# A change to a kernel

A Trainium2 kernel in raw Bass. Each change is traced through the code before it is run; then its result is given, and at the end why.

## The inputs

From the reference program:

~~~python
kernel_name = 'mk_gnn_preln_d1_gnn_r32_480b9d'
_drawn_inputs = setup_inputs
def setup_inputs(seed: int=0):
    np.random.seed(seed)
    _w = jnp.asarray
    def _rec_inputs():
        import jax
        import jax.numpy as jnp
        _gk = jax.random.key(seed)
        x = -0.000202 + 1 * jax.random.normal(jax.random.fold_in(_gk, 1), (50000, 128), jnp.float32)
        src = jax.random.randint(jax.random.fold_in(_gk, 2), (50000,), 0, 50000, jnp.int32)
        dst = jax.random.randint(jax.random.fold_in(_gk, 3), (50000,), 0, 50000, jnp.int32)
        _o = jnp.argsort(dst, stable=True)
        src = src[_o]
        dst = dst[_o]
        edge_type_32 = jax.random.randint(jax.random.fold_in(_gk, 12), (50000,), 0, 32, jnp.int32)
        edge_weight1 = jax.random.uniform(jax.random.fold_in(_gk, 13), (50000, 1), jnp.float32, 0.0, 0.999998)
        return (x, src, dst, edge_type_32, edge_weight1)
    x, src, dst, edge_type_32, edge_weight1 = _rec_inputs()
    def _L0_gnn_setup():
        import jax, jax.numpy as jnp
        import numpy as np
        N, E, D, F, R, B = (50000, 50000, 128, 128, 32, 8)
        key = jax.random.key(seed)
        ks = jax.random.split(key, 9)
        h = jax.random.normal(ks[0], (N, D), dtype=jnp.float32)
        src = jax.random.randint(ks[1], (E,), 0, N, dtype=jnp.int32)
        dst = jax.random.randint(ks[2], (E,), 0, N, dtype=jnp.int32)
        etype = jax.random.randint(ks[3], (E,), 0, R, dtype=jnp.int32)
        norm = jax.random.uniform(ks[4], (E, 1), dtype=jnp.float32)
        weight = jax.random.normal(ks[5], (B, D, F), dtype=jnp.float32) * (2.0 / (D + F)) ** 0.5
        w_comp = jax.random.normal(ks[6], (R, B), dtype=jnp.float32) * (2.0 / (R + B)) ** 0.5
        loop_weight = jax.random.normal(ks[7], (D, F), dtype=jnp.float32) * (2.0 / (D + F)) ** 0.5
        h_bias = jnp.zeros((F,), dtype=jnp.float32)
        return {'h': h, 'src': src, 'dst': dst, 'etype': etype, 'norm': norm, 'weight': weight, 'w_comp': w_comp, 'loop_weight': loop_weight, 'h_bias': h_bias}
    _L0_gnn_all = _L0_gnn_setup()
    _L0_gnn_in = {k: v for k, v in _L0_gnn_all.items() if k in ('weight', 'w_comp', 'loop_weight', 'h_bias')}
    del _L0_gnn_all
    return {'x': x, 'src': src, 'dst': dst, 'edge_type_32': edge_type_32, 'edge_weight1': edge_weight1, 'L0_gnn_weight': _L0_gnn_in['weight'], 'L0_gnn_w_comp': _L0_gnn_in['w_comp'], 'L0_gnn_loop_weight': _L0_gnn_in['loop_weight'], 'L0_gnn_h_bias': _L0_gnn_in['h_bias']}
def setup_inputs(seed=0):
    import zlib
    import numpy as np
    out = dict(_drawn_inputs(seed))
    spreads = {'L0_gnn_h_bias': (0.0, 0.1)}
    factors = {}
    for name, (base, spread) in spreads.items():
        noise = np.random.default_rng([zlib.crc32(name.encode()), seed]).standard_normal(out[name].shape)
        drawn = base * np.exp(spread * noise) if base else spread * noise
        out[name] = jnp.asarray(drawn.astype(out[name].dtype))
    for name, factor in factors.items():
        out[name] = (out[name] * factor).astype(out[name].dtype)
    return out
~~~

## The kernel

This version passes the check below. Parts that the changes do not touch are left out, as marked.

~~~python
from contextlib import ExitStack
import numpy as np
import concourse.bass as bass
from concourse import mybir
ALU = mybir.AluOpType
ACT = mybir.ActivationFunctionType
F32 = mybir.dt.float32
BF16 = mybir.dt.bfloat16
F16 = mybir.dt.float16
I32 = mybir.dt.int32
AX_X = mybir.AxisListType.X
P = 128
G = 4
# ... lines 14 to 25 stand in the diff
PREP_STEPS = 14
PICK_STEP = PREP + EARLY * PREP_STEPS
# ... lines 28 to 33 stand in the diff
    for g in range(first, count):
        step(g, g // ring, g % ring)
def hold(eng, passed):
# ... lines 37 to 43 left out
def is_before(g, n):
    return isinstance(g, int) and g < n
def tiles_of(edges):
# ... lines 47 to 53 stand in the diff
    EP = NT * P
    B = weight.shape[0]
    R = mix_weight.shape[0] // G
    F = loop_weight.shape[1]
# ... lines 58 to 74 stand in the diff
    with ctx:
        def sb(name, shape, dt=F32):
            return ctx.enter_context(nc.sbuf_tensor(name, shape, dt))
        def psum(name, shape, dt=F32):
            return ctx.enter_context(nc.psum_tensor(name, shape, dt))
        def sem(name):
            return ctx.enter_context(nc.semaphore(name))
        iota_i = sb("iota_i", [P, P], I32)
        part_i = sb("part_i", [P, 1], I32)
        iota_n = sb("iota_n", [P, P])
        part_f = sb("part_f", [P, 1])
# ... lines 86 to 90 left out
        win_i = sb("win_i", [P, BINS], I32)
        win_off = sb("win_off", [P, BINS])
        w_all = sb("w_all", [P, B, F])
        w_loop = sb("w_loop", [P, F])
        w_mix = sb("w_mix", [P, G * B])
        src_all = sb("src_all", [P, NT], I32)
        type_bc = sb("type_bc", [P, 2, TYPES, P], I32)
        kind_i = sb("kind_i", [P, 1], I32)
        kind_f = sb("kind_f", [P, 1])
        norm_all = sb("norm_all", [P, NT])
        dst_i = sb("dst_i", [P, NT], I32)
        dst_f = sb("dst_f", [P, NT])
# ... lines 103 to 109 stand in the diff
        signs = sb("signs", [P, SPAN, NT], BF16)
        below_sum = sb("below_sum", [P, SPAN])
        in_bin = sb("in_bin", [P, SPAN])
        bin_n = sb("bin_n", [P, BINS])
        bin_count = sb("bin_count", [P, SPAN, BINS], F16)
        bad16 = sb("bad16", [P, 1], F16)
        ones16 = sb("ones16", [P, 1], F16)
        falls = sb("falls", [P, NT])
        bad = sb("bad", [P, 4])
        hist = sb("hist", [1, BINS + 1])
        ones_row = sb("ones_row", [1, BINS])
        upto = sb("upto", [1, BINS])
# ... lines 122 to 128 stand in the diff
        mode_i = sb("mode_i", [1, 1], I32)
        xg = sb("xg", [P, RING, G, D])
        stats = sb("stats", [P, RING, DV, 6])
# ... lines 132 to 137 left out
        idx = sb("idx", [P, RING, G], I32)
# ... lines 139 to 142 left out
        z = sb("z", [P, RING, 3, F])
        u = sb("u", [P, RING, F])
        sum_a = sb("sum_a", [P, RING, F])
        sum_b = sb("sum_b", [P, RING, F])
        msg = sb("msg", [P, RING, G, C])
        xw = sb("xw", [P, LRING, G, D])
        nstats = sb("nstats", [P, NRING, G, 6])
        nmv = sb("nmv", [P, NRING, G, 2])
        nstd = sb("nstd", [P, NRING, G])
        nrstd = sb("nrstd", [P, NRING, G])
# ... lines 153 to 161 stand in the diff
        ccur = sb("ccur", [P, C])
        cdst = sb("cdst", [P, P])
        ceq = sb("ceq", [P, P])
        cwork = sb("cwork", [P, P])
        cc = sb("cc", [P, 8])
        cidx = sb("cidx", [P, 1], I32)
        y_ps = [psum(f"y_ps{r}", [P, B, F]) for r in range(RING)]
        hT_ps = psum("hT_ps", [P, G, P])
        mix_ps = psum("mix_ps", [P, 512])
        free_first, free_next = (NT - 3) % RING, (NT - 2) % RING
        win_ps = [y_ps[free_first][:, 0:G, :], y_ps[free_first][:, G:2 * G, :],
                  y_ps[free_next][:, 0:G, :], y_ps[free_next][:, G:2 * G, :]]
        hwT_ps = [hT_ps[:, :, :], mix_ps[:, :].rearrange("p (t e) -> p t e", t=G)]
        s_iotas = sem("s_iotas")
        passed = {e: sem(f"passed_{e}") for e in ("sp", "pool", "dve")}
        s_step = sem("s_step")
# ... lines 178 to 184 left out
        s_weights = sem("s_weights")
        s_loop = sem("s_loop")
        s_share = sem("s_share")
# ... lines 188 to 193 stand in the diff
        s_start = sem("s_start")
        s_table = sem("s_table")
        s_idx = sem("s_idx")
# ... lines 197 to 205 left out
        s_mix = sem("s_mix")
        s_relu = sem("s_relu")
        s_mix_ps = sem("s_mix_ps")
# ... lines 209 to 219 left out
        s_stored = [sem(f"s_stored{q}") for q in range(RING)]
        c_zero = sem("c_zero")
        c_zero_st = sem("c_zero_st")
        c_load = sem("c_load")
# ... lines 224 to 230 left out
        c_own = sem("c_own")
# ... lines 232 to 235 left out
        n_x = [sem(f"n_x{q}") for q in range(LRING)]
        n_seg = [sem(f"n_seg{q}") for q in range(LRING)]
# ... lines 238 to 250 left out
        X_WIN = x[0:(NW - 1) * P, :].rearrange("(w p) d -> p w d", p=P)
        OUT_WIN = out[0:(NW - 1) * P, :].rearrange("(w p) d -> p w d", p=P)
        LAST_FULL = NW - 1 - (NGW - 1) * G
        block = ctx.enter_context(nc.Block())
        @block.sync
        def _(sp):
            def load_types(c):
                if c >= 2:
                    sp.wait_ge(s_hot, (c - 1) * TYPES)
                groups = min(TYPES, NG - c * TYPES)
                for j in range(G):
                    sp.dma_start(type_bc[R * j:R * j + R, c % 2, 0:groups, :],
                                 type_rows[j:j + 1, c * TYPES:c * TYPES + groups, :].to_broadcast([R, groups, P])
                                 ).then_inc(s_types[c % 2], 16)
            sp.dma_start(src_all[:, 0:FIRST], src[:, 0:FIRST]).then_inc(s_src_first, 16)
            sp.dma_start(src_all[:, FIRST:NT], src[:, FIRST:NT]).then_inc(s_src, 16)
# ... lines 267 to 276 stand in the diff
                if g == 1:
# ... lines 278 to 297 stand in the diff
                if g == MODE_STORE:
# ... lines 299 to 306 stand in the diff
            sp.wait_ge(s_table, 16)
            compact = sp.value_load(mode, min_val=0, max_val=1)
# ... lines 309 to 320 stand in the diff
                for q in range(LRING):
                    sp.wait_ge(n_seg[q], 16 * G)
                    load_windows(q, q, row_tab, c_reload)
            def store_results(g, q, full=G, last=0):
                r = q % NRING
                sp.wait_ge(n_res, g + 1)
                if full:
                    sp.dma_start(OUT_WIN[:, bass.ds(g * G, full), :], res[:, r, 0:full, :]).then_inc(n_out[r], 16)
                if last:
                    sp.dma_start(out[(NW - 1) * P:N, :], res[0:last, r, full, :]).then_inc(n_out[r], 16)
            def reload_windows(g, n, q, full=G, last=0):
                store_results(g - LRING, q)
                load_windows(g, q, row_tab, n_seg[q], full, last)
            sweep(sp, NGW - 1, reload_windows, LRING, LRING, LRING)
            last_g = NGW - 1
            reload_windows(last_g, last_g // LRING, last_g % LRING, LAST_FULL, LAST)
            for g in range(NGW - LRING, last_g):
                store_results(g, g % NRING)
            store_results(last_g, last_g % NRING, LAST_FULL, LAST)
            for r in range(NRING):
                sp.wait_ge(n_out[r], 16 * (len(range(r, NGW, NRING)) + (r == last_g % NRING and LAST_FULL > 0)))
        @block.gpsimd
        def _(pool):
            nc.gpsimd.iota(iota_i[:, :], [[1, P]], base=0, channel_multiplier=0).then_inc(s_iotas, 1)
            nc.gpsimd.iota(part_i[:, :], [[0, 1]], base=0, channel_multiplier=1).then_inc(s_iotas, 1)
            nc.gpsimd.iota(win_i[:, :], [[P, BINS]], base=0, channel_multiplier=0).then_inc(s_iotas, 1)
            pool.wait_ge(s_src_first, 16)
            def add_pair(t, r):
                pool.wait_ge(s_z, t + 1)
                nc.gpsimd.tensor_tensor(u[:, r, :], z[:, r, 0, :], z[:, r, 1, :], ALU.add).then_inc(s_u, 1)
            def dst_column(g, n, q):
                if not is_before(g, RING):
                    pool.wait_ge(s_stored[q], n * 16)
                nc.gpsimd.tensor_copy(msg[:, q, :, F:C], dst_c[:, bass.ds(g * G, G)].unsqueeze(2)).then_inc(s_dst_col, 1)
            def gains(g, q):
# ... lines 356 to 359 left out
                    pool.wait_ge(s_mix, g - (RING - 1))
                nc.gpsimd.tensor_tensor(gain[:, q, :], norm_all[:, bass.ds(g * G, G)], rstd[:, q, :],
                                        ALU.mult).then_inc(s_gain, 1)
# ... lines 363 to 370 stand in the diff
                for w in range(EARLY):
                    if g == PREP + w * PREP_STEPS - 4:
                        ask_x(w)
                    if g == PICK_STEP - 7 + w:
                        pool.wait_ge(n_seg[w], 16 * G)
                        relative(w, 0, w, n_rel)
            def gathers(g, n, q):
                if not beyond(g, NG):
# ... lines 379 to 382 left out
                    nc.gpsimd.tensor_copy(idx[:, q, :], src_all[:, bass.ds(g * G, G)]).then_inc(s_idx, 1)
# ... lines 384 to 388 left out
                for j in range(G):
                    if g == 2 and j == G - 1:
                        add_pair(0, 0)
                    if not beyond(g, NG):
                        nc.gpsimd.indirect_dma_start(
                            xg[:, q, j, :], None, x, bass.IndirectOffsetOnAxis(ap=idx[:, q, j:j + 1], axis=0)
# ... lines 395 to 406 left out
            sweep(pool, NG, gathers)
            gathers(NG, NG // RING, NG % RING)
            for g in range(EARLY, EARLY + 2):
                ask_x(g)
            gathers(NG + 1, (NG + 1) // RING, (NG + 1) % RING)
            for g in range(EARLY + 2, LRING):
                ask_x(g)
            pool.wait_ge(s_table, 16)
            compact = pool.value_load(mode, min_val=0, max_val=1)
# ... lines 416 to 422 stand in the diff
                    nc.gpsimd.indirect_dma_start(
                        ccur[:, :], None, msgs, bass.IndirectOffsetOnAxis(ap=cidx[:, :], axis=0)).then_inc(c_cur, 16)
                    pool.wait_ge(c_new, t + 1)
                    hold(pool, passed["pool"])
                    nc.gpsimd.indirect_dma_start(
                        msgs, bass.IndirectOffsetOnAxis(ap=cidx[:, :], axis=0), ccur[:, :], None).then_inc(c_st, 16)
                    pool.wait_ge(c_st, t * 16 + 16)
                pool.wait_ge(c_reload, LRING * G * 16)
                pool.wait_ge(n_pick, PICKED)
                for g in range(EARLY):
                    relative(g, 0, g, c_rel)
                pool.wait_ge(c_pick, PICKED)
            def load_x(g, n, q, full=G, last=0):
                pool.wait_ge(n_res, g - LRING + 1)
                if full:
                    pool.dma_start(xw[:, q, 0:full, :], X_WIN[:, bass.ds(g * G, full), :]).then_inc(n_x[q], 16)
                if last:
                    pool.dma_start(xw[0:last, q, full, :], x[(NW - 1) * P:N, :]).then_inc(n_x[q], 16)
                window_relative(g - LAG, round_before(n, q, LAG, LRING), (q - LAG) % LRING)
            LAG = 3
            def window_relative(g, n, q, windows=G):
                pool.wait_ge(n_seg[q], n * (16 * G) + 16 * windows)
                if not is_before(g, NRING):
                    pool.wait_ge(n_pick, g - (NRING - 1))
                relative(g, n, q, n_rel, windows)
# ... lines 448 to 457 left out
        def _(act):
# ... lines 459 to 485 left out
            def window_std(g, q):
                r = q % NRING
                act.wait_ge(n_mv, g + 1)
                nc.scalar.activation(nstd[:, r, :], nmv[:, r, :, 1], ACT.Sqrt, bias=eps_col[:, 0:1]).then_inc(n_std, 1)
# ... lines 490 to 493 left out
            def window_hT(g, q):
# ... lines 495 to 498 left out
                nc.scalar.activation(hwT[:, r, :, :], hwT_ps[q % 2], ACT.Copy).then_inc(n_hT_sb, 1)
# ... lines 500 to 510 left out
            def step(g, n, q):
# ... lines 512 to 514 left out
                def normalised(tiles):
                    for j in tiles:
                        nc.scalar.activation(h[:, q, j, :], xg[:, q, j, :], ACT.Relu,
                                             bias=neg_mean[:, q, j:j + 1]).then_inc(s_relu, 1)
# ... lines 519 to 542 left out
            act.dma_start(dst_i[:, :], dst).then_inc(s_dst, 16)
            act.dma_start(next_i[:, :], dst_next).then_inc(s_dst, 16)
            act.dma_start(w_mix[:, :], mix_weight).then_inc(s_weights, 16)
            act.dma_start(w_all[:, :, :], weight.rearrange("b d f -> d b f")).then_inc(s_weights, 16)
# ... lines 547 to 578 left out
        def _(pe):
            def count_bins(half):
                counts = y_ps[RING - 1][0:1, 0:B // 2, :].rearrange("p b f -> p (b f)")
# ... lines 582 to 589 left out
            def products(g, q, j):
# ... lines 591 to 598 left out
                elif j == RING - 1:
# ... lines 600 to 602 left out
            def step(g, n, q):
# ... lines 604 to 608 left out
                messages(0)
                messages(1)
                messages(2)
                pe.wait_ge(s_hot, g + 1)
                if not is_before(g, 1):
                    pe.wait_ge(s_mix, g)
                nc.tensor.matmul(mix_ps[:, P:P + G * B], hotT[:, q, :], w_mix[:, :],
# ... lines 616 to 621 stand in the diff
                mm.then_inc(s_hT, 1)
                messages(3)
            step(0, 0, 0)
            count_bins(1)
            sweep(pe, NG - 1, step, first=1)
            step(NG - 1, (NG - 1) // RING, (NG - 1) % RING)
            def window_transposes(g, q):
                pe.wait_ge(n_h, g + 1)
                for j in range(G):
                    mm = nc.tensor.transpose(hwT_ps[q % 2][:, j, :], hw[:, q % NRING, j, :], ident[:, :])
                mm.then_inc(n_hT, 1)
            pe.wait_ge(s_table, 16)
            compact = pe.value_load(mode, min_val=0, max_val=1)
            pe.wait_ge(s_hT_sb, NG)
            window_transposes(0, 0)
            products(NG - 1, (NG - 1) % RING, 0)
            products(NG - 1, (NG - 1) % RING, 1)
            pe.wait_ge(s_mix, NG)
            window_transposes(1, 1)
            products(NG - 1, (NG - 1) % RING, 2)
            products(NG - 1, (NG - 1) % RING, 3)
            with pe.If(compact > 0):
                pe.wait_ge(n_hT_sb, 2)
                with pe.Fori(0, NT) as t:
# ... lines 646 to 648 left out
                    nc.tensor.matmul(mix_ps[:, 0:F], ceq[:, :], cm[:, 0:F], start=True, stop=True).then_inc(c_sum, 1)
                pe.wait_ge(c_pick, PICKED)
            def window_sums(g, q, windows=G):
                r = q % NRING
                pe.wait_ge(n_hT_sb, g + 1)
                pe.wait_ge(n_pick, g + 1)
                if not is_before(g, NRING):
                    pe.wait_ge(n_res, g - (NRING - 1))
# ... lines 657 to 668 stand in the diff
                window_transposes(g, q)
                window_sums(g - 1, (q - 1) % LRING)
            pe.wait_ge(s_loop, 16 * 3)
            window_sums(0, 0)
            sweep(pe, NGW, node_step, LRING, LRING, 2)
            g = NGW - 1
            window_sums(g, g % LRING, LAST_FULL + 1)
        @block.vector
        def _(dve):
            nc.vector.memset(ones[:, :], 1.0)
            nc.vector.memset(eps_col[:, :], EPS).then_inc(s_consts, 1)
            nc.vector.memset(ones16[:, :], 1.0)
            nc.vector.memset(ones_row[:, :], 1.0)
            dve.wait_ge(s_iotas, 3)
            nc.vector.tensor_copy(iota_n[:, :], iota_i[:, :])
            nc.vector.tensor_copy(part_f[:, :], part_i[:, :])
            nc.vector.tensor_copy(win_off[:, :], win_i[:, :])
            nc.vector.tensor_scalar(kind_i[:, :], part_i[:, :], R - 1, None, ALU.bitwise_and).then_inc(s_step, 1)
            dve.wait_ge(s_step, 1)
            nc.vector.tensor_scalar(ident[:, :], iota_n[:, :], part_f[:, 0:1], None, ALU.is_equal)
            nc.vector.tensor_scalar(below[:, :], iota_n[:, :], part_f[:, 0:1], None, ALU.is_lt)
            nc.vector.tensor_copy(kind_f[:, :], kind_i[:, :])
# ... lines 691 to 712 stand in the diff
                dve.wait_ge(s_below, hi)
                if half == 0:
                    nc.vector.tensor_scalar(in_bin[:, 0:1], below_sum[:, 0:1], 0.5, NT / 2, ALU.mult, ALU.add)
                else:
                    nc.vector.tensor_scalar(bad[:, 1:2], below_sum[:, SPAN - 1:SPAN], NT - 0.5, None,
                                            ALU.is_lt).then_inc(s_step, 1)
                lo1 = max(lo, 1)
                nc.vector.tensor_tensor(in_bin[:, lo1:hi], below_sum[:, lo1:hi], below_sum[:, lo1 - 1:hi - 1],
                                        ALU.subtract).then_inc(s_share, 1)
# ... lines 722 to 728 stand in the diff
                    ins = nc.vector.tensor_scalar(bin_count[:, k, :], bin_n[:, :], bins[:, k:k + 1], in_bin[:, k:k + 1],
                                                  ALU.is_equal, ALU.mult)
                ins.then_inc(s_bins, 1)
            def copy_hist():
                dve.wait_ge(s_hist, 1)
                nc.vector.tensor_copy(hist[:, :], y_ps[RING - 1][0:1, 0:B // 2, :].rearrange("p b f -> p (b f)")[
                    :, 0:BINS + 1]).then_inc(s_meta, 1)
# ... lines 736 to 765 stand in the diff
                                                      in1=first, op0=ALU.mult, op1=ALU.add)
            def sum_high(g, q, j, base):
                r, before = (q * G + j) % RING, g * (3 * G) + 3 * j + (base - 5)
                if base == 5:
                    dve.wait_ge(s_z_high, g * G + j + 1)
                    first = z[:, r, 2, :]
                    if not is_before(g, 1) or j >= RING:
                        dve.wait_ge(s_msg, g * G + j - (RING - 1))
                else:
                    dve.wait_ge(s_b, before)
                    first = sum_b[:, r, :]
                add(sum_b[:, r, :], r, mix[:, q, j, :], base, first).then_inc(s_b, 1)
            def sum_low(g, q, j, base):
                r, before = (q * G + j) % RING, g * (2 * G) + 2 * j + (base - 2)
                if base == 2:
                    dve.wait_ge(s_u, g * G + j + 1)
                    first = u[:, r, :]
                else:
                    dve.wait_ge(s_b, g * (3 * G) + 3 * j + 3)
                    dve.wait_ge(s_a, before)
                    first = sum_a[:, r, :]
                add(sum_a[:, r, :], r, mix[:, q, j, :], base, first).then_inc(s_a, 1)
            def message(g, n, q, j):
                r = (q * G + j) % RING
                if j == 0 and not is_before(g, RING):
                    dve.wait_ge(s_stored[q], n * 16)
                dve.wait_ge(s_a, g * (2 * G) + 2 * j + 2)
                nc.vector.tensor_tensor(msg[:, q, j, 0:F], sum_a[:, r, :], sum_b[:, r, :], ALU.add).then_inc(s_msg, 1)
# ... lines 794 to 823 left out
            def one_hot(g, q):
# ... lines 825 to 828 left out
                nc.vector.tensor_scalar(hotT[:, q, :], type_bc[:, g // TYPES % 2, g % TYPES, :], kind_f[:, 0:1], None,
                                        ALU.is_equal).then_inc(s_hot, 1)
            def means(g, q):
# ... lines 832 to 841 stand in the diff
                r = q % NRING
                if 0 in tiles:
                    dve.wait_ge(n_x[q], n * 16 + 16 * x_loads)
                for j in tiles:
                    nc.vector.bn_stats(nstats[:, r, j, :], xw[:, q, j, :]).then_inc(n_bn, 1)
            def window_rows(g, q, first=0, windows=G):
# ... lines 848 to 851 left out
                return picks(r, first, windows)
# ... lines 853 to 862 left out
            def window_shift(g, q):
                r = q % NRING
                dve.wait_ge(n_rstd, g + 1)
                nc.vector.scalar_tensor_tensor(out=shift[:, r, :], in0=nmv[:, r, :, 0], scalar=-1.0,
                                               in1=nrstd[:, r, :], op0=ALU.mult, op1=ALU.mult).then_inc(n_shift, 1)
            def early_windows(g):
                k, odd = (g - PREP) // 2, (g - PREP) % 2
                w, o = k // (PREP_STEPS // 2), k % (PREP_STEPS // 2)
                if not odd and 0 <= w < EARLY:
                    if o < G:
                        window_stats(w, 0, w, range(o, o + 1))
                    elif o == G:
                        window_means(w, w)
                    elif o == G + 1:
# ... lines 877 to 879 left out
                w, j = (g - PICK_STEP) // (2 * G), (g - PICK_STEP) % (2 * G) // 2
                if not odd and 0 <= w < PICKED:
# ... lines 882 to 884 left out
            def step(g, n, q):
                more, here = not beyond(g, NG - 1), not beyond(g, NG)
# ... lines 887 to 893 left out
                if more:
                    means(g + 1, (q + 1) % RING)
                tile_slot(g, n, q, 2, False)
                if here:
                    dve.wait_ge(s_gain, g + 1)
                    dve.wait_ge(s_mix_ps, g + 1)
                    nc.vector.tensor_tensor(mix[:, q, :, :],
                                            mix_ps[:, P:P + G * B].rearrange("p (t b) -> p t b", t=G),
                                            gain[:, q, :].unsqueeze(2).to_broadcast([P, G, B]),
                                            ALU.mult).then_inc(s_mix, 1)
                tile_slot(g, n, q, 3, False)
                if more:
# ... lines 906 to 922 left out
            sweep(dve, NG - 1, step, first=1)
            step(NG - 1, (NG - 1) // RING, (NG - 1) % RING)
            dve.wait_ge(s_table, 16)
            compact = dve.value_load(mode, min_val=0, max_val=1)
            step(NG, NG // RING, NG % RING)
            last = NG - 1, (NG - 1) // RING, (NG - 1) % RING
            sum_low(last[0], last[2], G - 1, 2)
# ... lines 930 to 938 stand in the diff
                    nc.vector.tensor_copy(cc[:, 7:8], cz[:, F:C]).then_inc(c_zero, 1)
                    dve.wait_ge(c_zero_st, w * 16 + 16)
                    hold(dve, passed["dve"])
                with dve.Fori(0, NT) as t:
                    tile_dst = cm[:, F:C]
                    dve.wait_ge(c_load, t * 16 + 16)
                    nc.vector.tensor_scalar(cdst[:, :], ones[:, :], tile_dst, None, ALU.mult).then_inc(c_dst, 1)
# ... lines 946 to 952 stand in the diff
                    dve.wait_ge(c_step, t * 7 + 4)
                    nc.vector.tensor_reduce(cc[:, 0:1], cwork[:, :], AX_X, ALU.add).then_inc(c_step, 1)
                    dve.wait_ge(c_step, t * 7 + 5)
                    nc.vector.scalar_tensor_tensor(out=cc[:, 2:3], in0=cc[:, 0:1], scalar=1.0, in1=cc[:, 1:2],
                                                   op0=ALU.min, op1=ALU.max).then_inc(c_step, 1)
# ... lines 958 to 964 stand in the diff
                    nc.vector.tensor_tensor(ccur[:, 0:F], ccur[:, 0:F], mix_ps[:, 0:F], ALU.add).then_inc(c_new, 1)
                dve.wait_ge(c_rel, EARLY)
                for g in range(PICKED):
                    picks(g, 0, G).then_inc(c_pick, 1)
            def results(g, n, q, windows=G):
                r = q % NRING
                dve.wait_ge(n_y, g + 1)
                if not is_before(g, NRING):
                    dve.wait_ge(n_out[r], n * (16 * LRING // NRING) + 16 * (q // NRING))
                nc.vector.scalar_tensor_tensor(out=res[:, r, 0:windows, :], in0=win_ps[r][:, 0:windows, :], scalar=0.0,
                                               in1=xw[:, q, 0:windows, :], op0=ALU.max,
                                               op1=ALU.add).then_inc(n_res, 1)
            def node_step(g, n, q, windows=G, x_loads=1):
                ahead, ahead_n, ahead_q = g + 1, round_after(n, q, LRING), (q + 1) % LRING
# ... lines 979 to 982 left out
                window_rows(ahead, ahead_q, 0, windows).then_inc(n_pick, 1)
                window_means(ahead, ahead_q)
                if not is_before(g, EARLY - 1):
                    results(g - 2, round_before(n, q, 2, LRING), (q - 2) % LRING)
                window_rstd(ahead, ahead_q)
            results(0, 0, 0)
            window_rows(PICKED, PICKED).then_inc(n_pick, 1)
            sweep(dve, NGW - 2, node_step, LRING, LRING, EARLY - 1)
            g = NGW - 2
            node_step(g, g // LRING, g % LRING, LAST_FULL + 1, 1 + (LAST_FULL > 0))
            window_shift(NGW - 1, (NGW - 1) % LRING)
            for g in (NGW - 3, NGW - 2):
                results(g, g // LRING, g % LRING)
            g = NGW - 1
            results(g, g // LRING, g % LRING, LAST_FULL + 1)
def kernel(**inputs):
# ... lines 999 to 1002 left out
    def give(name, a):
        arrays[name] = np.ascontiguousarray(a)
        args.append(nc.dram_tensor(name, arrays[name].shape, mybir.dt.from_np(arrays[name].dtype),
                                   kind="ExternalInput").ap())
    N = inputs["x"].shape[0]
    tiles = tiles_of(inputs["src"].shape[0])
    def edge_row(name, pad):
        a = inputs[name].reshape(-1)
        rows = np.full((P * tiles,), pad, a.dtype)
        rows[0:a.shape[0]] = a
        return rows
    def group_cols(name, pad):
        return edge_row(name, pad).reshape(tiles // G, P, G).transpose(1, 0, 2).reshape(P, tiles)
# ... lines 1016 to 1021 stand in the diff
    for j in range(G):
        mix_weight[j * R:j * R + R, j * B:j * B + B] = w_comp
    give("x", inputs["x"])
    give("src", group_cols("src", 0))
    give("dst_cols", group_cols("dst", pad_node(N)))
    give("dst", dst)
# ... lines 1028 to 1033 stand in the diff
    give("bias", inputs["L0_gnn_h_bias"])
    args.append(nc.dram_tensor("out", inputs["x"].shape, F32, kind="ExternalOutput").ap())
    build_layer(nc, *args)
    r = run_bass_kernel_spmd(nc, [arrays], core_ids=[0])
    return r.results[0]["out"]
~~~

## The check

Each version is built for the chip and then run in the instruction-level simulator with its race detector on. The run must end, and the outputs must be finite and agree with the reference within bounds. A version can fail by a data race, a semaphore race, a deadlock, NaN or inf, wrong values, a read of memory that it has not written, or a refusal by the build. The simulator fills memory that was never written with NaN and refuses most reads of bytes that still belong to an earlier tile.

## Change 1, to the kernel above

~~~diff
--- before.py
+++ after.py
@@ -14,12 +14,13 @@
 RING = 3
 TYPES = 7
 EPS = 1e-5
-CHUNKS = 2
+HALVES = 2
 FIRST = 8
 DV = 2
 NRING = 4
 LRING = 8
-SEG_P = 96
+HALF = P // 2
+SEG_P = 104
 EARLY = 4
 PICKED = 3
 PREP = 7
@@ -28,6 +29,7 @@
 SEG_STEP = 44
 MODE_STORE = 40
 SPAN = 8
+CROWD_STEP = 18
 ROW_STEPS = 8
 ROW_EVERY = 4
 def sweep(eng, count, step, ring=RING, peel=5, first=0):
@@ -47,7 +49,7 @@
     return -(-edges // (P * G)) * G
 def pad_node(nodes):
     return -(-nodes // P) * P
-def build_layer(nc, x, src, dst_cols, dst, dst_next, type_rows, norm, weight, mix_weight, loop_weight, bias, out):
+def build_layer(nc, x, src, dst_cols, dst, dst_next, type_rows, norm, dst_far, weight, mix_weight, loop_weight, bias, out):
     N, D = x.shape
     NT = src.shape[1]
     NG = NT // G
@@ -58,17 +60,18 @@
     NW = -(-N // P)
     LAST = N - (NW - 1) * P
     NGW = -(-NW // G)
-    SEG = SEG_P * CHUNKS
+    SEG = SEG_P * HALVES
+    FRONT = P
     BINS = NGW * G + SPAN
     EARLY_ROWS = LRING * G * SEG
     DST_PAD = pad_node(N)
-    NODE_ROWS = (NW + 1) * P
-    DUMMY = EP + NODE_ROWS
+    NODES = FRONT + EP + P
+    DUMMY = NODES + (NW + 1) * P
     ROWS = DUMMY + P
     C = F + 1
     assert D == P and F == P and R * G == P and 2 * G * P <= 1024 and B == 8
-    assert EARLY_ROWS <= 4 * RING * G * P and NG > PICK_STEP + 2 * G * PICKED
-    assert DST_PAD == NW * P and BINS <= 511 and NG > RING and NGW > LRING and LRING % NRING == 0
+    assert EARLY_ROWS <= 5 * RING * G * P and NG > PICK_STEP + 2 * G * PICKED
+    assert SEG_P < FRONT and DST_PAD == NW * P and BINS <= 511 and NG > RING and NGW > LRING and LRING % NRING == 0
     msgs = nc.dram_tensor("msgs", [ROWS, C], F32, kind="Internal").ap()
     mode = nc.dram_tensor("mode", [1, 1], I32, kind="Internal").ap()
     ctx = ExitStack()
@@ -103,7 +106,12 @@
         dst_c = sb("dst_c", [P, NT], I32)
         next_i = sb("next_i", [P, 1], I32)
         next_f = sb("next_f", [P, 1])
+        dst_far_i = sb("dst_far_i", [P, NT], I32)
+        half_off = sb("half_off", [P, NGW * G, HALVES])
+        crowded = sb("crowded", [P, 1])
+        crowded16 = sb("crowded16", [P, 1], F16)
         first_bin = sb("first_bin", [P, 1], I32)
+        first_dst = sb("first_dst", [P, 1], I32)
         first_binf = sb("first_binf", [P, 1])
         bins = sb("bins", [P, SPAN])
         limits = sb("limits", [P, SPAN])
@@ -122,7 +130,6 @@
         start = sb("start", [1, BINS])
         start_c = sb("start_c", [1, BINS])
         node_row = sb("node_row", [1, BINS])
-        big = sb("big", [1, BINS])
         row_tab = sb("row_tab", [1, BINS], I32)
         early_tab = sb("early_tab", [1, LRING * G], I32)
         mode_f = sb("mode_f", [1, 4])
@@ -153,9 +160,9 @@
         shift = sb("shift", [P, NRING, G])
         hw = sb("hw", [P, NRING, G, D])
         hwT = sb("hwT", [P, NRING, G, P])
-        seg = sb("seg", [P, LRING, G, CHUNKS, C])
-        rel = sb("rel", [SEG_P, NRING, G, CHUNKS])
-        pick = sb("pick", [P, NRING, G, CHUNKS, P])
+        seg = sb("seg", [P, LRING, G, HALVES, C])
+        rel = sb("rel", [SEG_P, NRING, G, HALVES])
+        pick = sb("pick", [P, NRING, G, HALVES, HALF])
         res = sb("res", [P, NRING, G, F])
         cz = sb("cz", [P, C])
         cm = sb("cm", [P, C])
@@ -188,6 +195,11 @@
         s_floats = sem("s_floats")
         s_meta = sem("s_meta")
         s_limits = sem("s_limits")
+        s_far = sem("s_far")
+        s_front = sem("s_front")
+        s_front_st = sem("s_front_st")
+        s_crowded = sem("s_crowded")
+        s_crowded_sum = sem("s_crowded_sum")
         s_below = sem("s_below")
         s_bins = sem("s_bins")
         s_hist = sem("s_hist")
@@ -267,10 +279,11 @@
             load_types(0)
             sp.dma_start(norm_all[:, :], norm).then_inc(s_norm, 16)
             sp.dma_start(dst_c[:, :], dst_cols).then_inc(s_dst_c, 16)
+            sp.dma_start(dst_far_i[:, :], dst_far).then_inc(s_far, 16)
             def store_messages(g, n, q):
                 sp.wait_ge(s_msg, g * G + G)
                 sp.wait_ge(s_dst_col, g + 1)
-                sp.dma_start(msgs[g * G * P:(g + 1) * G * P, :].rearrange("(p t) c -> p (t c)", t=G),
+                sp.dma_start(msgs[FRONT + g * G * P:FRONT + (g + 1) * G * P, :].rearrange("(p t) c -> p (t c)", t=G),
                              msg[:, q, :, :].rearrange("p t c -> p (t c)")).then_inc(s_stored[q], 16)
                 if g % TYPES == 0 and (g // TYPES + 1) * TYPES < NG:
                     load_types(g // TYPES + 1)
@@ -278,20 +291,22 @@
                     load_node_constants()
             def load_node_constants():
                 sp.dma_start(w_loop[:, :], loop_weight).then_inc(s_loop, 16)
-                sp.dma_start(seg[SEG_P:SEG_P + 1, :, :, CHUNKS - 1, 0:F].rearrange("p q j f -> p (q j) f"),
-                             bias.rearrange("(a b f) -> a b f", a=1, b=1).to_broadcast([1, LRING * G, F])
+                sp.dma_start(seg[SEG_P:SEG_P + 1, :, :, :, 0:F].rearrange("p q j c f -> p (q j c) f"),
+                             bias.rearrange("(a b f) -> a b f", a=1, b=1).to_broadcast([1, LRING * G * HALVES, F])
                              ).then_inc(s_loop, 16)
                 sp.wait_ge(s_consts, 1)
-                sp.dma_start(pick[SEG_P:SEG_P + 1, :, :, CHUNKS - 1, :].rearrange("p r j n -> p (r j) n"),
+                sp.dma_start(pick[SEG_P:SEG_P + 1, :, :, :, :].rearrange("p r j c n -> p (r j) (c n)"),
                              ones[SEG_P:SEG_P + 1, :].unsqueeze(1).to_broadcast([1, NRING * G, P])).then_inc(s_loop, 16)
+                sp.wait_ge(s_front, 1)
+                sp.dma_start(msgs[0:FRONT, :], cz[:, :]).then_inc(s_front_st, 16)
             def load_windows(g, q, table, done, full=G, last=0):
                 windows = full + (last > 0)
                 _, rows = nc.values_load_multi_w_load_instructions(
                     table[0:1, bass.ds(g * G, windows)], (mybir.EngineType.SP,), min_val=0, max_val=ROWS - SEG,
-                    skip_runtime_bounds_check_because="first_row is clamped to EP - SEG or counts compacted rows")
+                    skip_runtime_bounds_check_because="a window's row is clamped to the edges' rows or counts compacted rows")
                 for j, row in enumerate(rows):
-                    sp.dma_start(seg[0:SEG_P, q, j, :, :].rearrange("p c f -> p (c f)"),
-                                 msgs[bass.ds(row, SEG), :].rearrange("(p c) f -> p (c f)", c=CHUNKS)
+                    sp.dma_start(seg[0:SEG_P, q, j, :, :],
+                                 msgs[bass.ds(row, SEG), :].rearrange("(c p) f -> p c f", c=HALVES)
                                  ).then_inc(done, 16)
             for g in range(NG):
                 store_messages(g, g // RING, g % RING)
@@ -299,8 +314,9 @@
                     sp.wait_ge(s_start, 1)
                     sp.dma_start(mode, mode_i[:, :]).then_inc(s_table, 16)
                 if g == SEG_STEP:
+                    sp.wait_ge(s_front_st, 16)
                     for q in range(RING):
-                        sp.wait_ge(s_stored[q], 16 * 4)
+                        sp.wait_ge(s_stored[q], 16 * 5)
                 if 0 <= g - SEG_STEP < LRING:
                     early = g - SEG_STEP
                     load_windows(early, early, early_tab, n_seg[early])
@@ -309,12 +325,12 @@
             for q in range(RING):
                 sp.wait_ge(s_stored[q], 16 * len(range(q, NG, RING)))
             with sp.If(compact > 0):
-                with sp.Fori(0, NW + 2) as w:
+                with sp.Fori(0, NW + 3) as w:
                     sp.wait_ge(c_zero, w + 1)
                     hold(sp, passed["sp"])
-                    sp.dma_start(msgs[bass.ds(w * P + EP, P), :], cz[:, :]).then_inc(c_zero_st, 16)
+                    sp.dma_start(msgs[bass.ds(w * P + (FRONT + EP), P), :], cz[:, :]).then_inc(c_zero_st, 16)
                 with sp.Fori(0, NT) as t:
-                    sp.dma_start(cm[:, :], msgs[bass.ds(t * P, P), :]).then_inc(c_load, 16)
+                    sp.dma_start(cm[:, :], msgs[bass.ds(t * P + FRONT, P), :]).then_inc(c_load, 16)
                     sp.wait_ge(c_st, t * 16 + 16)
                     hold(sp, passed["sp"])
                 sp.wait_ge(n_rel, EARLY)
@@ -363,8 +379,8 @@
             def relative(g, n, q, done, windows=G):
                 r = q % NRING
                 nc.gpsimd.tensor_tensor(rel[:, r, 0:windows, :], seg[0:SEG_P, q, 0:windows, :, F],
-                                        win_off[0:SEG_P, bass.ds(g * G, windows)].unsqueeze(2).to_broadcast(
-                                            [SEG_P, windows, CHUNKS]), ALU.subtract).then_inc(done, 1)
+                                        half_off[0:SEG_P, bass.ds(g * G, windows), :],
+                                        ALU.subtract).then_inc(done, 1)
             def ask_x(g):
                 pool.dma_start(xw[:, g, :, :], X_WIN[:, g * G:(g + 1) * G, :]).then_inc(n_x[g], 16)
             def early_windows(g):
@@ -416,7 +432,7 @@
             for t in range((NG - 1) * G, NT):
                 add_pair(t, t % RING)
             with pool.If(compact > 0):
-                pool.wait_ge(c_zero_st, (NW + 2) * 16)
+                pool.wait_ge(c_zero_st, (NW + 3) * 16)
                 with pool.Fori(0, NT) as t:
                     pool.wait_ge(c_idx, t + 1)
                     hold(pool, passed["pool"])
@@ -616,6 +632,10 @@
                                  start=True, stop=True).then_inc(s_mix_ps, 1)
                 if is_before(g, 1):
                     count_bins(0)
+                if g == CROWD_STEP:
+                    pe.wait_ge(s_crowded, 1)
+                    nc.tensor.matmul(mix_ps[0:1, 0:1], ones16[:, :], crowded16[:, :],
+                                     start=True, stop=True).then_inc(s_crowded_sum, 1)
                 pe.wait_ge(s_relu, g * G + G)
                 for j in range(G):
                     mm = nc.tensor.transpose(hT_ps[:, j, :], h[:, q, j, :], ident[:, :])
@@ -657,12 +677,12 @@
                 else:
                     pe.wait_ge(s_a, 2 * (NT - 2 + g // 2))
                 for j in range(windows):
-                    y = win_ps[r][:, j, :]
-                    nc.tensor.matmul(y, hwT[:, r, j, :], w_loop[:, :], start=True, stop=False)
-                    nc.tensor.matmul(y, pick[:, r, j, 0, :][0:SEG_P], seg[0:SEG_P, q, j, 0, 0:F],
-                                     start=False, stop=False)
-                    mm = nc.tensor.matmul(y, pick[:, r, j, 1, :][0:SEG_P + 1], seg[0:SEG_P + 1, q, j, 1, 0:F],
-                                          start=False, stop=True)
+                    nc.tensor.matmul(win_ps[r][:, j, :], hwT[:, r, j, :], w_loop[:, :], start=True, stop=False)
+                for j in range(windows):
+                    for c in range(HALVES):
+                        mm = nc.tensor.matmul(win_ps[r][:, j, :][c * HALF:(c + 1) * HALF],
+                                              pick[:, r, j, c, :][0:SEG_P + 1], seg[0:SEG_P + 1, q, j, c, 0:F],
+                                              start=False, stop=True)
                 mm.then_inc(n_y, 1)
             def node_step(g, n, q):
                 pe.wait_ge(n_hT_sb, g - 1)
@@ -691,22 +711,24 @@
             nc.vector.tensor_scalar(bin_n[:, :], win_off[:, :], 1.0 / P, None, ALU.mult).then_inc(s_step, 1)
             def bin_limits():
                 dve.wait_ge(s_dst, 32)
+                nc.vector.tensor_scalar(first_dst[:, :], dst_i[:, 0:1], HALF, None, ALU.add).then_inc(s_step, 1)
                 nc.vector.tensor_copy(dst_f[:, :], dst_i[:, :]).then_inc(s_floats, 1)
                 nc.vector.tensor_copy(next_f[:, :], next_i[:, :])
-                nc.vector.tensor_scalar(first_bin[:, :], dst_i[:, 0:1], P.bit_length() - 1, None,
+                dve.wait_ge(s_step, 3)
+                nc.vector.tensor_scalar(first_bin[:, :], first_dst[:, :], P.bit_length() - 1, None,
                                         ALU.logical_shift_right).then_inc(s_step, 1)
-                dve.wait_ge(s_step, 3)
+                dve.wait_ge(s_step, 4)
                 nc.vector.tensor_copy(first_binf[:, :], first_bin[:, :]).then_inc(s_step, 1)
-                dve.wait_ge(s_step, 4)
+                dve.wait_ge(s_step, 5)
                 nc.vector.tensor_scalar(bins[:, :], iota_n[:, 0:SPAN], first_binf[:, 0:1], None, ALU.add).then_inc(s_step, 1)
-                dve.wait_ge(s_step, 5)
-                nc.vector.tensor_scalar(limits[:, :], bins[:, :], float(P), P - 0.5, ALU.mult,
+                dve.wait_ge(s_step, 6)
+                nc.vector.tensor_scalar(limits[:, :], bins[:, :], float(P), HALF - 0.5, ALU.mult,
                                         ALU.add).then_inc(s_limits, 1)
             def check_order():
                 nc.vector.tensor_tensor(falls[:, 0:NT - 1], dst_f[:, 0:NT - 1], dst_f[:, 1:NT], ALU.is_gt)
                 nc.vector.tensor_tensor(falls[:, NT - 1:NT], dst_f[:, NT - 1:NT], next_f[:, :],
                                         ALU.is_gt).then_inc(s_step, 1)
-                dve.wait_ge(s_step, 6)
+                dve.wait_ge(s_step, 7)
                 nc.vector.tensor_reduce(bad[:, 0:1], falls[:, :], AX_X, ALU.max).then_inc(s_step, 1)
             def bin_counts(half):
                 lo, hi = half * (SPAN // 2), (half + 1) * (SPAN // 2)
@@ -722,7 +744,7 @@
                 dve.wait_ge(s_share, 2 * half + 1)
                 nc.vector.tensor_scalar(in_bin[:, lo1:hi], in_bin[:, lo1:hi], 0.5, None, ALU.mult).then_inc(s_share, 1)
                 if half == 1:
-                    dve.wait_ge(s_step, 8)
+                    dve.wait_ge(s_step, 9)
                     nc.vector.tensor_tensor(bad16[:, :], bad[:, 0:1], bad[:, 1:2], ALU.max)
                 dve.wait_ge(s_share, 2 * half + 2)
                 for k in range(lo, hi):
@@ -736,30 +758,44 @@
             def row_step(k):
                 if k == 0:
                     dve.wait_ge(s_meta, 1)
-                    nc.vector.tensor_tensor_scan(upto[:, :], ones_row[:, :], hist[:, 0:BINS], 0.0, ALU.mult, ALU.add)
+                    nc.vector.memset(cz[:, 0:F], 0.0)
+                    nc.vector.memset(cz[:, F:C], -1.0).then_inc(s_front, 1)
+                    dve.wait_ge(s_far, 16)
+                    nc.vector.tensor_scalar(dst_far_i[:, :], dst_far_i[:, :], HALF.bit_length() - 1, None,
+                                            ALU.arith_shift_right).then_inc(s_step, 1)
                 elif k == 1:
-                    nc.vector.tensor_scalar(node_row[:, :], win_off[0:1, :], float(EP), None, ALU.add)
-                    nc.vector.tensor_scalar(big[:, :], hist[:, 0:BINS], float(SEG), None, ALU.is_gt).then_inc(s_step, 1)
+                    nc.vector.tensor_scalar(dst_i[:, :], dst_i[:, :], HALF.bit_length() - 1, None,
+                                            ALU.logical_shift_right).then_inc(s_step, 1)
+                    nc.vector.tensor_copy(half_off[:, :, 0], win_off[:, 0:NGW * G])
                 elif k == 2:
-                    dve.wait_ge(s_step, 9)
-                    nc.vector.tensor_reduce(mode_f[:, 0:1], big[:, :], AX_X, ALU.max)
+                    dve.wait_ge(s_step, 11)
+                    nc.vector.tensor_tensor(falls[:, :], dst_i[:, :], dst_far_i[:, :], ALU.is_equal).then_inc(s_step, 1)
+                    nc.vector.tensor_scalar(half_off[:, :, 1], win_off[:, 0:NGW * G], float(HALF), None, ALU.add)
                 elif k == 3:
-                    nc.vector.tensor_tensor(start[:, :], upto[:, :], hist[:, 0:BINS], ALU.subtract).then_inc(s_step, 1)
+                    dve.wait_ge(s_step, 12)
+                    nc.vector.tensor_reduce(crowded[:, :], falls[:, :], AX_X, ALU.max).then_inc(s_step, 1)
+                    dve.wait_ge(s_step, 13)
+                    nc.vector.tensor_copy(crowded16[:, :], crowded[:, :]).then_inc(s_crowded, 1)
                 elif k == 4:
-                    dve.wait_ge(s_step, 10)
-                    nc.vector.tensor_tensor(mode_f[:, 1:2], mode_f[:, 0:1], hist[:, BINS:BINS + 1], ALU.add)
-                    nc.vector.tensor_scalar(start_c[:, :], start[:, :], float(EP - SEG), None,
-                                            ALU.min).then_inc(s_step, 1)
+                    nc.vector.tensor_tensor_scan(upto[:, :], ones_row[:, :], hist[:, 0:BINS], 0.0, ALU.mult,
+                                                 ALU.add).then_inc(s_step, 1)
+                    nc.vector.tensor_scalar(node_row[:, :], win_off[0:1, :], float(NODES + HALF - SEG_P), None, ALU.add)
                 elif k == 5:
-                    dve.wait_ge(s_step, 11)
+                    dve.wait_ge(s_step, 14)
+                    nc.vector.tensor_scalar(start_c[:, :], upto[:, :], float(EP - SEG_P), float(FRONT - SEG_P),
+                                            ALU.min, ALU.add).then_inc(s_step, 1)
+                    dve.wait_ge(s_crowded_sum, 1)
+                    nc.vector.tensor_tensor(mode_f[:, 1:2], mix_ps[0:1, 0:1], hist[:, BINS:BINS + 1], ALU.add)
+                    nc.vector.tensor_scalar(early_tab[:, :], upto[:, 0:LRING * G], float(EARLY_ROWS - SEG_P),
+                                            float(FRONT - SEG_P), ALU.min, ALU.add)
+                elif k == 6:
+                    dve.wait_ge(s_step, 15)
                     nc.vector.tensor_scalar(mode_f[:, 2:3], mode_f[:, 1:2], 0.5, None, ALU.is_gt)
-                    nc.vector.tensor_scalar(early_tab[:, :], start[:, 0:LRING * G], float(EARLY_ROWS - SEG), None, ALU.min)
-                elif k == 6:
-                    nc.vector.tensor_tensor(upto[:, :], node_row[:, :], start_c[:, :], ALU.subtract).then_inc(s_step, 1)
+                    nc.vector.tensor_tensor(start[:, :], node_row[:, :], start_c[:, :], ALU.subtract).then_inc(s_step, 1)
                 else:
-                    dve.wait_ge(s_step, 12)
+                    dve.wait_ge(s_step, 16)
                     nc.vector.tensor_copy(mode_i[:, :], mode_f[:, 2:3])
-                    nc.vector.scalar_tensor_tensor(out=row_tab[:, :], in0=upto[:, :], scalar=mode_f[0:1, 2:3],
+                    nc.vector.scalar_tensor_tensor(out=row_tab[:, :], in0=start[:, :], scalar=mode_f[0:1, 2:3],
                                                    in1=start_c[:, :], op0=ALU.mult, op1=ALU.add).then_inc(s_start, 1)
             def add(acc, r, c, base, first):
                 return nc.vector.scalar_tensor_tensor(out=acc, in0=y_ps[r][:, base, :], scalar=c[:, base:base + 1],
@@ -832,10 +868,10 @@
                 dve.wait_ge(s_bn, g * (2 * DV) + 2 * DV)
                 nc.vector.tensor_scalar(neg_mean[:, q, 0:DV], mv[:, q, :, 0], -1.0, None, ALU.mult).then_inc(s_mean, 1)
             def picks(r, first, windows):
-                shape = [SEG_P, (windows - first) * CHUNKS, P]
+                shape = [SEG_P, (windows - first) * HALVES, HALF]
                 return nc.vector.tensor_tensor(
                     pick[0:SEG_P, r, first:windows, :, :].rearrange("p j c n -> p (j c) n"),
-                    iota_n[0:SEG_P, :].unsqueeze(1).to_broadcast(shape),
+                    iota_n[0:SEG_P, 0:HALF].unsqueeze(1).to_broadcast(shape),
                     rel[:, r, first:windows, :].rearrange("p j c -> p (j c)").unsqueeze(2).to_broadcast(shape),
                     ALU.is_equal)
             def window_stats(g, n, q, tiles, x_loads=1):
@@ -930,9 +966,9 @@
             sum_low(last[0], last[2], G - 1, 3)
             message(*last, G - 1)
             with dve.If(compact > 0):
-                nc.vector.memset(cz[:, 0:F], 0.0)
-                nc.vector.tensor_scalar(cz[:, F:C], part_f[:, :], -float(P), None, ALU.add).then_inc(c_own, 1)
-                with dve.Fori(0, NW + 2) as w:
+                dve.wait_ge(s_front_st, 16)
+                nc.vector.tensor_scalar(cz[:, F:C], part_f[:, :], -2.0 * P, None, ALU.add).then_inc(c_own, 1)
+                with dve.Fori(0, NW + 3) as w:
                     dve.wait_ge(c_own, w + 1)
                     nc.vector.tensor_scalar(cz[:, F:C], cz[:, F:C], float(P), None, ALU.add).then_inc(c_own, 1)
                     dve.wait_ge(c_own, w + 2)
@@ -946,7 +982,7 @@
                     dve.wait_ge(c_row, t + 1)
                     nc.vector.tensor_scalar(ceq[:, :], hT_ps[:, 0, :], tile_dst, None, ALU.is_equal).then_inc(c_step, 1)
                     nc.vector.tensor_scalar(cc[:, 1:2], tile_dst, N - 0.5, None, ALU.is_gt).then_inc(c_step, 1)
-                    nc.vector.scalar_tensor_tensor(out=cc[:, 3:4], in0=part_f[:, :], scalar=float(DUMMY - EP),
+                    nc.vector.scalar_tensor_tensor(out=cc[:, 3:4], in0=part_f[:, :], scalar=float(DUMMY - NODES),
                                                    in1=tile_dst, op0=ALU.add, op1=ALU.subtract).then_inc(c_step, 1)
                     dve.wait_ge(c_step, t * 7 + 3)
                     nc.vector.tensor_tensor(cwork[:, :], ceq[:, :], below[:, :], ALU.mult).then_inc(c_step, 1)
@@ -958,7 +994,7 @@
                     dve.wait_ge(c_step, t * 7 + 6)
                     nc.vector.tensor_tensor(cc[:, 4:5], cc[:, 2:3], cc[:, 3:4], ALU.mult).then_inc(c_step, 1)
                     dve.wait_ge(c_step, t * 7 + 7)
-                    nc.vector.scalar_tensor_tensor(out=cidx[:, :], in0=tile_dst, scalar=float(EP), in1=cc[:, 4:5],
+                    nc.vector.scalar_tensor_tensor(out=cidx[:, :], in0=tile_dst, scalar=float(NODES), in1=cc[:, 4:5],
                                                    op0=ALU.add, op1=ALU.add).then_inc(c_idx, 1)
                     dve.wait_ge(c_cur, t * 16 + 16)
                     dve.wait_ge(c_sum, t + 1)
@@ -1016,6 +1052,8 @@
     dst = edge_row("dst", pad_node(N)).reshape(P, tiles)
     dst_next = np.full((P, 1), pad_node(N), dst.dtype)
     dst_next[0:P - 1, 0] = dst[1:P, 0]
+    dst_far = np.full((P * tiles,), -1, dst.dtype)
+    dst_far[0:inputs["dst"].size - SEG_P] = inputs["dst"].reshape(-1)[SEG_P:]
     w_comp = inputs["L0_gnn_w_comp"]
     R, B = w_comp.shape
     mix_weight = np.zeros((G * R, G * B), w_comp.dtype)
@@ -1028,6 +1066,7 @@
     give("dst_next", dst_next)
     give("type_rows", edge_row("edge_type_32", 0).reshape(tiles // G, P, G).transpose(2, 0, 1))
     give("norm", group_cols("edge_weight1", 0))
+    give("dst_far", dst_far.reshape(P, tiles))
     give("weight", inputs["L0_gnn_weight"])
     give("mix_weight", mix_weight)
     give("loop_weight", inputs["L0_gnn_loop_weight"])
~~~

### Trace

1. The diff, in order.
- Constants: `CHUNKS` becomes `HALVES = 2`, `HALF = 64`, `SEG_P` goes 96 to 104, and `CROWD_STEP = 18` is new.
- Layout: `SEG = 208`, `FRONT = 128`, `NODES = FRONT + EP + P`, and `DUMMY` moves.
- SBUF: adds `dst_far_i`, `half_off`, `crowded`, `crowded16` and `first_dst`, drops `big`, and reshapes `rel` and `pick`.
- Semaphores: `s_far`, `s_front`, `s_front_st`, `s_crowded`, `s_crowded_sum`.
- SP: loads dst_far, shifts message stores by `FRONT`, writes bias and ones to row 104 for both halves, stores the front rows, and loads windows as `(c p)`. Compaction has NW+3 zero stores.
- Pool: `relative` subtracts `half_off`, and its zero wait becomes NW+3.
- PE: a 1x1 crowd matmul into `mix_ps`, and `window_sums` split into two loops.
- DVE: limits moved by 64, `s_step` renumbered, row steps rewritten, `picks` 64 wide, compaction offsets changed.
- Host: builds `dst_far`.

2. Row arithmetic. EP = 98*512 = 50176, NW = 391, NGW = 98, BINS = 400. Limits are 128b+63.5, so `upto[b]` counts edges with dst < 128b+64. The window starts at `min(upto, 50072) + 24`. Half 0 takes message rows upto-104 to upto-1, and half 1 takes upto to upto+103. Largest end: 50072+24+208 = 50304 = FRONT+EP. In bounds.

3. Can the front rows be unwritten, or match by accident? `msgs[0:FRONT, :]` is filled from `cz`, with 0 messages and dst -1. Window 0 gives rel -1 in half 0 and -65 in half 1, and neither equals 0..63. The early loads follow `sp.wait_ge(s_front_st, 16)`. Closed.

4. Early rows: LRING*G*SEG = 8*4*208 = 6656, against 5*3*4*128 = 7680 in the new assert. Three waits for `16 * 5` cover groups 0..14, i.e. 7680 rows plus the front. SEG_STEP is 44, so those stores are already issued. Closed.

5. `s_step` values: kind_i 1, bin_n 2, first_dst 3, first_bin 4, first_binf 5, bins 6, falls 7, reduce 8, the bad column 9. Row steps: dst_far shift 10, dst_i shift 11, compare 12, crowded 13, upto 14, start_c 15, start 16. The waits 3, 4, 5, 6, 7, 9, 11, 12, 13, 14, 15, 16 agree. `mode_f[:, 1:2]` is written after increment 15 and read in row step 6. The slots between hold DVE waits on DVE increments, though their exact placement is left out.

6. Crowding test: position i compares dst[i]>>6 with dst[i+104]>>6, with pad -1 shifting to -1. Equality means over 104 edges in one half. The mean is 64, so `mode` stays 0 unless a half is very full, and then compaction handles it.

7. Does `sp.wait_ge(s_front, 1)` inside `load_node_constants` block? SP reaches it at `if g == 1`, after storing groups 0 and 1. DVE's message for group 5 waits `s_stored[2]` at 16, group 2's store. Row step 0 must therefore come before that message. Its input `s_meta` follows `count_bins(1)`, which runs between PE steps 0 and 1. The DVE step that calls row step 0 is left out. PE step 18 likewise needs row step 3 earlier. With ROW_EVERY = 4, a start at step 4 would satisfy both, but the printed lines do not settle it.

8. The crowd matmul: `mix_ps[0:1, 0:1]` is written right after the matmul that raises `s_mix_ps`. DVE may then read `mix_ps[:, P:P + G * B]` of the same bank, and only `s_crowded` has been awaited in between. Are the bytes shared? No: column 0 against columns 128..159. The bank and quadrant 0 are shared, and the Trainium skill's PSUM page calls concurrent access by two engines a collision. Likewise, the later DVE read of `mix_ps[0:1, 0:1]` shares the bank with the next mix matmul; whether it is ordered before that one depends on lines that are left out. This is a timing-dependent hazard. The values are complete before each read, since both reads wait on their own producers.

9. Operand shapes of the window matmuls. K is 105 rows from partition 0. Output partitions are 0..63 or 64..127, legal column starts. Row 104 holds bias in `seg` and ones in `pick` for both halves, through `"p (q j c) f"` with uniform stride C. PE waits `s_loop` at 48 for three DMAs. `picks` writes only partitions 0..103. Bias is thus added once per node. Closed.

10. PSUM flags in `window_sums`. `win_ps[r]` is a 4x128 fp32 slice, 2048 bytes per partition: exactly one bank. The previous order completed window j (start, accumulate, accumulate) before window j+1 started. The new first loop issues `nc.tensor.matmul(win_ps[r][:, j, :], hwT[:, r, j, :], w_loop[:, :], start=True, stop=False)` for every j. Does a later start disturb an earlier window? The PSUM page states that a first_mm matmul clears written bits over the whole 2 KiB bank on each quadrant it writes, here all four quadrants.

11. By hand for g = 0, windows = 4:
- j=0 start: bits of columns 0..127 set, data = hw0 @ w_loop.
- j=1 start: all bank bits cleared, columns 128..255 set.
- j=2 start: cleared, columns 256..383 set.
- j=3 start: cleared, columns 384..511 set.
Second loop, j=0, c=0, `start=False`: the bits of columns 0..127 in partitions 0..63 are clear, so the product overwrites the loop term. c=1 does the same in partitions 64..127. j=1 and j=2 lose theirs too. Only j=3 adds properly. The two halves use different quadrants, so they do not rescue each other.

12. A middle group such as g = 50 uses the same bank pattern. The last group has LAST_FULL = 391-1-97*4 = 2, so windows = 3: windows 0 and 1 lose the term and window 2 keeps it. `results` then computes max(win_ps, 0) + xw from finite but incomplete sums. About three quarters of nodes lack the `hw @ w_loop` contribution, which is of order one.

13. Compaction is internally consistent. The zero stores begin at FRONT+EP; cz starts at part-256, first stored as part-128, and NW+3 blocks of 128 end at ROWS = NODES+(NW+2)*128. `cidx` uses NODES and the dummy rows use DUMMY-NODES. Compacted starts are NODES+64-104+128w, giving each half its 64 node rows. It neither causes nor hides the fault in step 11.

14. Ranking: the erased loop term is certain on every schedule and, by the PSUM page, raises no error on a chip, where it gives finite wrong outputs. The `mix_ps` bank overlap of step 8 is possible and would come earlier, but depends on timing; the row-step placement of step 7 is unseen. The forecast is wrong values.

Verdict before the run: it gives wrong values (chance of passing: 5 in 100).

### Result

The version failed with a data race.

~~~text
PsumBankConflict: PSUM bank conflict (core 0): DVE READ(mix_ps) and the earlier PE WRITE(mix_ps) both use PSUM bank 7, partitions 0-31, and nothing orders them: the earlier instruction is PE instruction #243 and engine DVE is only synchronized with PE instructions through #242.
Prior Instruction I-13457 :  PE Matmult wait:S[s_crowded]>=1 out=[dt.float32@mix_ps_set:[[512, 1], [1, 1]]] in=[dt.float16@crowded16_set:[[1, 128], [1, 1]], dt.float16@ones16_set:[[1, 128], [1, 1]]] start_tensor_calc=True stop_tensor_calc=True tile_size=(128, 32) tile_position=(0, 0)  update:S[s_crowded_sum]++1
Current Instruction I-19027 : DVE TensorTensor wait:S[s_mix_ps]>=19 out=[dt.float32@mix_set:[[96, 128], [1, 32]]] in=[dt.float32@mix_ps_set+128:[[512, 128], [1, 32]], dt.float32@gain_set:[[12, 128], [1, 4], [0, 8]]] op=AluOpType.mult  update:S[s_mix]++1
~~~

## Trying a fix

Step 8 found it: PE #243 raises `s_crowded_sum`, whereas DVE's bank 7 read waits only for `s_mix_ps` at 19, thus PE #242. Step 8's later crowd read is moved to group 18 too, ahead of the next mix matmul. Step 11's separate bank-clearing fault is mended too.

~~~diff
--- before.py
+++ after.py
@@ -629,12 +629,12 @@
                 if not is_before(g, 1):
                     pe.wait_ge(s_mix, g)
+                if g == CROWD_STEP:
+                    pe.wait_ge(s_crowded, 1)
+                    nc.tensor.matmul(mix_ps[0:1, 0:1], ones16[:, :], crowded16[:, :],
+                                     start=True, stop=True).then_inc(s_crowded_sum, 1)
                 nc.tensor.matmul(mix_ps[:, P:P + G * B], hotT[:, q, :], w_mix[:, :],
                                  start=True, stop=True).then_inc(s_mix_ps, 1)
                 if is_before(g, 1):
                     count_bins(0)
-                if g == CROWD_STEP:
-                    pe.wait_ge(s_crowded, 1)
-                    nc.tensor.matmul(mix_ps[0:1, 0:1], ones16[:, :], crowded16[:, :],
-                                     start=True, stop=True).then_inc(s_crowded_sum, 1)
                 pe.wait_ge(s_relu, g * G + G)
                 for j in range(G):
@@ -679,5 +679,4 @@
                 for j in range(windows):
                     nc.tensor.matmul(win_ps[r][:, j, :], hwT[:, r, j, :], w_loop[:, :], start=True, stop=False)
-                for j in range(windows):
                     for c in range(HALVES):
                         mm = nc.tensor.matmul(win_ps[r][:, j, :][c * HALF:(c + 1) * HALF],
@@ -785,6 +784,4 @@
                     nc.vector.tensor_scalar(start_c[:, :], upto[:, :], float(EP - SEG_P), float(FRONT - SEG_P),
                                             ALU.min, ALU.add).then_inc(s_step, 1)
-                    dve.wait_ge(s_crowded_sum, 1)
-                    nc.vector.tensor_tensor(mode_f[:, 1:2], mix_ps[0:1, 0:1], hist[:, BINS:BINS + 1], ALU.add)
                     nc.vector.tensor_scalar(early_tab[:, :], upto[:, 0:LRING * G], float(EARLY_ROWS - SEG_P),
                                             float(FRONT - SEG_P), ALU.min, ALU.add)
@@ -934,4 +931,7 @@
                     dve.wait_ge(s_gain, g + 1)
                     dve.wait_ge(s_mix_ps, g + 1)
+                    if g == CROWD_STEP:
+                        dve.wait_ge(s_crowded_sum, 1)
+                        nc.vector.tensor_tensor(mode_f[:, 1:2], mix_ps[0:1, 0:1], hist[:, BINS:BINS + 1], ALU.add)
                     nc.vector.tensor_tensor(mix[:, q, :, :],
                                             mix_ps[:, P:P + G * B].rearrange("p (t b) -> p t b", t=G),
~~~

At group 18 both matmuls now precede `s_mix_ps` reaching 19, and both DVE reads precede `s_mix` reaching 19, which the next mix matmul awaits. Each window also finishes before another start clears its bank. The risk is the left-out placement: row step 3 must come before the group 18 mix read, and row step 5 likely after it. The spacing of `ROW_EVERY = 4` makes that likely, so a pass is favoured. Chance of passing: 77 in 100.

The patched version passed the check.

The pass bears out the new order around group 18. The patched version was not run on a chip. Both faults were mended at once, so the window hunk is not proven alone. The patch cures the race but gives up the batch of `w_loop` matmuls. "Waits only for" is loose: `dve.wait_ge(s_gain, g + 1)` precedes that read too. The forecast guessed at left-out row-step placement. Another place to mend the windows: in the first loop, `start=True` for j = 0 alone, and in the second loop, `stop=True` for the last window alone.

## Why change 1 failed

The deciding rule, on the PSUM page and in the message, is order per bank and quadrant, not per byte. Before the change each group had one matmul before the multiply into this bank's mix columns, and it raised the semaphore that DVE awaited; `pe.wait_ge(s_mix, g)` kept the next one behind that read.

For the windows, the page's rule is that a start clears written bits over the whole bank on the quadrants it writes, and a later matmul without start overwrites there. Finishing one window before the next start protected the sums.

On a chip (not run) the page says an overlapping TensorE write and VectorE read raise `PSUM_COLLISION` and mostly corrupt the read, so harm is possible whenever the timings meet.

The trace in hindsight. Step 8 found the exact pair and the shared quadrant. Step 14 then called it "possible" and dependent on timing, and ranked it below the erased loop term. The assumption was that the race must happen in time to be reported. The check runs a race detector, and the missing order is fixed by the code: `.then_inc(s_mix_ps, 1)` stands before the crowd matmul. Group 18 also precedes every `window_sums`, so this fault is met first.

Steps 10 to 12 describe a second fault by the PSUM page's zero-region rule. The failing run reports only the conflict, and the patched version mends both, so no run shows the wrong values by themselves.

Step 5 lists the `mode_f[:, 1:2]` write after increment 15 yet says the waits agree. The wait for 15 does not cover that write, and its cover lies in slots that are left out. The patched version moves the write to group 18, where increment 15 covers it if row step 5 comes later, as is likely.

To carry over. When a matmul is added to a PSUM bank that another engine already reads, check that every such read in the same quadrant is ordered either after that matmul, for example by a wait for an increment on it, on a later matmul or on a drain behind it, or before it, for example by a wait for the read before the matmul starts, whatever columns each uses. Rank a missing order between two conflicting accesses that both run as certain under a race detector, unless another fault stops the run first.
